# A change to a kernel

A Trainium2 kernel in raw Bass. Each change is traced through the code before it is run; then its result is given, and at the end why.

## The inputs

From the reference program:

~~~python
kernel_name = 'mk_hybrid_d1_jaxref_r8_97f304'
~~~

The reference program's inputs, by name, type and shape:

~~~text
L0_attn_a_x: float32 [4, 1024, 128]
L0_attn_a_Wqkv: float32 [128, 384]
L0_attn_a_Wo: float32 [128, 128]
L0_attn_a_bo: float32 [128]
L0_attn_b_Wq: float32 [128, 1024]
L0_attn_b_Wk: float32 [128, 1024]
L0_attn_b_Wv: float32 [128, 1024]
L0_attn_b_Wo: float32 [1024, 128]
L0_attn_b_bo: float32 [128]
L0_attn_b_rel_pos_bias: float32 [16, 128]
L0_ffn_w_gate: int32 [384, 128]
L0_ffn_w_up: int32 [384, 128]
L0_ffn_w_down: int32 [128, 384]
~~~

## The kernel

This version passes the check below. Parts that the changes do not touch are left out, as marked.

~~~python
import numpy as np
import concourse.bass as bass
from concourse import mybir
from concourse.alu_op_type import AluOpType as ALU
from contextlib import ExitStack
F32 = mybir.dt.float32
BF16 = mybir.dt.bfloat16
I32 = mybir.dt.int32
ACT = mybir.ActivationFunctionType
AX = mybir.AxisListType
ds = bass.ds
P = 128
B, T, D = 4, 1024, 128
NT = B * T // P
CH = 512
NC = B * T // CH
TPC = CH // P
NQ = T // P
HEADS = 16
HD_A = D // HEADS
HD_B = 64
HID = 384
NH = HID // P
EPS = 1e-5
W_SCALE = float(np.float32(1.0 / 127.0))
LOW = -3.0e38
RANGE = 128
LROW = 3 * RANGE
G4 = 4
UNITS = B * HEADS // G4
NPROD = 9
ROW_M = NPROD * HD_A
ROWS = 96
VW = HD_A + 1
VU = NQ * G4 * VW
PAIRS = HEADS // 2
ITERS = B * PAIRS
def tok_tiles(x):
    return x.rearrange("b (n p) d -> p (b n) d", p=P)
def rope_tables():
    half = HD_A // 2
    inv = (np.float32(1.0) / np.power(np.float32(10000.0), np.arange(half, dtype=np.float32) / np.float32(half))).astype(np.float32)
    ang = (np.arange(T, dtype=np.float32)[:, None] * inv[None, :]).astype(np.float32)
    both = np.stack([np.cos(ang.astype(np.float64)), np.sin(ang.astype(np.float64))])
    return np.ascontiguousarray(np.repeat(both, 2, axis=-1).transpose(0, 2, 1)).astype(np.float32)
# ... lines 46 to 59 stand in the diff
        lrow = sb("bias_rows", [HEADS, LROW])
        stat = sb("stat", [P, TPC, 6])
        mv = sb("mean_var", [P, TPC, 2])
# ... lines 63 to 75 stand in the diff
        lrow_ready, lrow_stored = sem("lrow_ready"), sem("lrow_stored")
        stats_done, aggr_done, var_ready, rstd_ready = sem("stats_done"), sem("aggr_done"), sem("var_ready"), sem("rstd_ready")
        xn_ready, xn_T, xnT_ready = sem("xn_ready"), sem("xn_T"), sem("xnT_ready")
# ... lines 79 to 95 stand in the diff
                sp.dma_start(relrow[:, :], rel).then_inc(rel_loaded, 16)
# ... lines 97 to 158 stand in the diff
                        dst = vb[:, u * VU:u * VU + TPC * G4 * VW].rearrange("p (t j w) -> p t j w", t=TPC, j=G4)[:, :, :, 0:HD_A]
# ... lines 160 to 178 stand in the diff
                    wait_alone(dve, stats_done, n + 1, g.seen_dve)
                    for t in range(TPC):
                        ins = dve.bn_aggr(mv[:, t, :], stat[:, t, :])
                    ins.then_inc(aggr_done, 1)
                    dve.wait_ge(aggr_done, n + 1)
# ... lines 184 to 247 stand in the diff
          ([(5, 4, 1, 0), (7, 4, 3, 1)], [(0, 1, 1, 2, 5), (1, 1, 3, 2, 7)])]
BEFORE += [([(qt, 0, TPC, 0)], [(0, 1, TPC, 1, qt)]) for qt in range(TPC, NQ)]
FIRST_PASS = DIAGONALS + BEFORE
KINDS = 3
SECOND_PASS = [(qc, kt, max(0, kt * P - qc * CH)) for qc in range(T // CH) for kt in range((qc + 1) * TPC)]
STEPS = len(SECOND_PASS)
DIAG_STEPS = [s for s, (qc, kt, _) in enumerate(SECOND_PASS) if kt >= qc * TPC]
TILES = G4 * len(FIRST_PASS)
# ... lines 256 to 268 left out
PLACES = interleave()
EARLY = PLACES[-1][1]
def rope_attention(nc, g):
# ... lines 272 to 278 stand in the diff
        m_all = sb("row_max_joined", [P, G4 * NQ])
        mneg = sb("neg_max_parts", [P, 3, G4 * NQ], BF16)
        mrest = sb("max_rest", [P, G4 * NQ])
        mrow = sb("max_rows", [3 * G4 * NQ, P], BF16)
# ... lines 283 to 291 stand in the diff
        mx_set, diag_zeroed = sem("mx_set"), sem("diag_zeroed")
        v_unit, s2_done, exp_done, pv_done = sem("v_unit"), sem("s2_done"), sem("exp_done"), sem("pv_done")
        o_cleared, o_out, o_T, o_in, o_rden, o_norm = (
            sem("o_cleared"), sem("o_out"), sem("o_T"), sem("o_in"), sem("o_rden"), sem("o_norm"))
        bank = lambda n, k=1: g.ps[:, n * CH:(n + k) * CH]
# ... lines 297 to 301 left out
        def q_side(i):
            return stack[i][:, 0, :, :]
        def k_side(i):
            return stack[i][:, 1, :, :]
# ... lines 306 to 328 stand in the diff
                def half(u, i, ahead):
# ... lines 330 to 336 stand in the diff
                    for k in range(3):
                        half(v * 3 + (k + 1), (k + 1) % 3, True)
                half(UNITS - 3, (UNITS - 3) % 3, True)
                half(UNITS - 2, (UNITS - 2) % 3, True)
                for i in range(3):
# ... lines 342 to 349 stand in the diff
                        for x in range(2):
                            wait_alone(pool, exp_done, u * (2 * STEPS) + (2 * s + x + 1), g.seen_pool)
                            block_ = pt[s % 3][:, 2 * x:2 * x + 2, off:off + P]
                            pool.affine_select(out=block_, in_=block_, compare_op=ALU.is_ge, fill=0.0, base=0,
                                               pattern=[[0, 2], [1, P]], channel_multiplier=-1).then_inc(diag_zeroed, 1)
# ... lines 355 to 358 left out
                def normalise(u, n, qc):
                    wait_alone(pool, o_rden, n + 1, g.seen_pool)
                    first = (u // 4) * (NQ * D) + (u % 4) * (G4 * HD_A) + qc * (TPC * D)
                    out = g.O[:, ds(first, TPC * D)].rearrange("p (t c) -> p t c", t=TPC)[:, :, 0:G4 * HD_A]
                    pool.tensor_tensor(out.rearrange("p t (j d) -> p t j d", j=G4), o_raw[:, :, :, 0:HD_A],
                                       rden[:, :, :].unsqueeze(3).broadcast_to([P, TPC, G4, HD_A]), ALU.mult).then_inc(o_norm, 1)
# ... lines 365 to 369 left out
            def _(act):
                def values(u, i):
                    act.wait_ge(pv_done, STEPS * (u - 2) if not isinstance(u, int) else max(0, STEPS * (u - 2)))
                    act.copy(vu[i][:, :, :, :].rearrange("p t j w -> p (t j w)"), g.V[:, ds(u * VU, VU)]).then_inc(v_unit, 1)
                def o_back(n):
# ... lines 375 to 377 left out
                    act.copy(o_raw[:, :, :, :], psX.rearrange("p (t j w) -> p t j w", t=TPC, j=G4)[:, :, :, 0:VW]).then_inc(o_in, 1)
                def o_evac(n, pv):
# ... lines 380 to 382 left out
                    act.copy(oT[:, :], psO).then_inc(o_out, 1)
                def half(u, i, first, ahead):
                    if ahead:
                        values(u + 1, (i + 1) % 3)
                    for s, (qc, kt, off) in enumerate(SECOND_PASS):
                        for x in range(2):
# ... lines 389 to 391 left out
                            act.activation(pt[s % 3][:, 2 * x:2 * x + 2, off:CH], psS[x][:, :, off:CH], ACT.Exp,
                                           scale=float(HD_A) ** -0.5).then_inc(exp_done, 1)
# ... lines 394 to 403 left out
                def max_row(u):
                    act.wait_ge(m_T, u + 1)
                    act.wait_ge(m_loaded, 16 * u)
                    act.copy(mrow[:, :], psX[0:3 * G4 * NQ, 0:P // 2].bitcast(BF16)).then_inc(m_row, 1)
                act.copy(vu[0][:, :, :, :].rearrange("p t j w -> p (t j w)"), g.V[:, 0:VU]).then_inc(v_unit, 1)
# ... lines 409 to 419 left out
            def _(dve):
                def banks(u, lo, hi):
                    for n in range(lo, hi):
                        h, (_, reductions) = n // len(FIRST_PASS), FIRST_PASS[n % len(FIRST_PASS)]
                        dve.wait_ge(p1_done, u * TILES + (n + 1))
                        for col, tiles, w, kind, qt in reductions:
                            src = ps1[n % 2][:, col * P:(col + tiles * w) * P].rearrange("p (t k) -> p t k", t=tiles)
                            ins = dve.reduce_max(mx[:, kind, h, qt:qt + tiles], src, AX.X)
                        ins.then_inc(p1_max, 1)
                def split_max(u):
                    dve.wait_ge(p1_max, TILES * (u + 1))
                    dve.reduce_max(m_all[:, :], mx[:, :, :, :].rearrange("p k h q -> p (h q) k"), AX.X).then_inc(joined, 1)
# ... lines 432 to 435 left out
                    dve.tensor_scalar(mneg[:, 0, :], m, -1.0, None, ALU.mult).then_inc(mneg1, 1)
                    dve.wait_ge(mneg1, u + 1)
                    dve.scalar_tensor_tensor(mrest[:, :], m, -1.0, mneg[:, 0, :], ALU.mult, ALU.subtract).then_inc(mrest1, 1)
# ... lines 439 to 441 left out
                    dve.tensor_tensor(mneg[:, 2, :], mrest[:, :], mneg[:, 1, :], ALU.subtract).then_inc(mneg3, 1)
# ... lines 443 to 457 left out
                dve.memset(mx[:, :, :, :], LOW).then_inc(mx_set, 1)
# ... lines 459 to 472 left out
            def _(pe):
                def loaded(i, n):
                    pe.wait_ge(st_loaded[i], n * (16 * 19))
# ... lines 476 to 518 left out
                def max_transposed(u):
# ... lines 520 to 522 left out
                    pe.transpose(psX[0:3 * G4 * NQ, 0:P // 2].bitcast(BF16), mneg[:, :, :].rearrange("p s n -> p (s n)"), g.identb[:, :]).then_inc(m_T, 1)
                def half(u, i, first, ahead=True, after=True, filled=0):
                    pe.wait_ge(m_loaded, 16 * (u + 1))
                    for s in range(STEPS):
                        for slot in range(SLOTS_1):
                            if slot < 2:
                                scores2(u, i, s, slot, first)
                            elif s > 0:
                                weighted(u, i, s - 1, first)
                            elif not first:
# ... lines 533 to 535 left out
                            elif after and s >= LATER:
# ... lines 537 to 539 left out
                        if s == 1 and not first:
                            o_transposed(u * 2 - 1, lambda: pe.wait_ge(m_row, u + 1))
                        if s == TPC + 1:
# ... lines 543 to 550 stand in the diff
                scores1(0, 0, 0, TILES)
                max_transposed(0)
                loaded(1, 1)
                scores1(1, 1, 0, EARLY)
                half(0, 0, True, filled=1)
                with pe.Fori(0, (UNITS - 4) // 3) as v:
                    for k in range(3):
                        half(v * 3 + (k + 1), (k + 1) % 3, False, filled=v + ((k + 3) // 3 + 1))
                half(UNITS - 3, (UNITS - 3) % 3, False, filled=(UNITS - 1) // 3 + 1)
                half(UNITS - 2, (UNITS - 2) % 3, False, True, False)
                half(UNITS - 1, (UNITS - 1) % 3, False, False, False)
                weighted(UNITS - 1, (UNITS - 1) % 3, STEPS - 1, False)
                o_transposed(2 * UNITS - 1, lambda: pe.wait_ge(o_in, 2 * UNITS - 1))
def ffn(nc, g, second, out):
    with ExitStack() as c:
        tag = "2" if second else "1"
        sb = lambda name, shape, dt=F32: c.enter_context(nc.sbuf_tensor(name + tag, shape, dt))
        sem = lambda name: g.ctx.enter_context(nc.semaphore(name + tag))
# ... lines 569 to 582 left out
        xnT = sb("f_xnT", [P, CH])
# ... lines 584 to 587 left out
        att_loaded, att_T, attT_ready, added_mm, xb_ready = (
            sem("att_loaded"), sem("att_T"), sem("attT_ready"), sem("added_mm"), sem("xb_ready"))
        xc_ready, stats_done, aggr_done, var_ready, rstd_ready, xn_ready = (
            sem("xc_ready"), sem("f_stats"), sem("f_aggr"), sem("f_var"), sem("f_rstd"), sem("f_xn"))
        xn_T, xnT_ready, gate_mm, up_mm, silu_done, h_ready = (
            sem("f_xn_T"), sem("f_xnT"), sem("gate_mm"), sem("up_mm"), sem("silu_done"), sem("h_ready"))
        y_mm, y_ready, y_T, x2_ready, x_kept = sem("y_mm"), sem("y_ready"), sem("y_T"), sem("x2_ready"), sem("x_kept")
        stats2_done, aggr2_done, var2_ready, rstd2_ready, xe_ready, xe_T, xeT_ready = (
            sem("e_stats"), sem("e_aggr"), sem("e_var"), sem("e_rstd"), sem("e_xn"), sem("e_T"), sem("e_xnT"))
        bank = lambda n: g.ps[:, n * CH:(n + 1) * CH]
        psG, psU = [bank(0), bank(1)], [bank(2), bank(3)]
        psY, psF, psA, psT = bank(4), bank(5), bank(6), bank(7)
# ... lines 600 to 602 left out
        def run(eng, front, body):
            front(0, 0)
            body(0, 0, True, True)
            with eng.Fori(0, (NC - 2) // 2) as v:
                for k in range(2):
                    body(v * 2 + (k + 1), (k + 1) % 2, False, True)
            body(NC - 1, (NC - 1) % 2, False, False)
        with nc.Block() as block:
            @block.sync
            def _(sp):
                def load(n):
                    sp.wait_ge(att_T, n)
                    src = g.yT if second else g.O
                    sp.dma_start(att[:, :], src[:, ds(n * CH, CH)]).then_inc(att_loaded, 16)
                def keep(n):
                    sp.wait_ge(x2_ready, n + 1)
                    if second:
                        dst = tok_tiles(out)[:, ds(n * TPC, TPC), :]
                        sp.dma_start(dst, x2[:, :, :]).then_inc(x_kept, 16)
                    else:
                        sp.dma_start(g.X[:, ds(n * TPC, TPC), :], x2[:, :, :]).then_inc(x_kept, 16)
# ... lines 624 to 628 left out
                sp.wait_ge(x_kept, 16 * NC)
            @block.gpsimd
            def _(pool):
                def front(n, i):
                    pool.wait_ge(xc_ready, n)
                    pool.tensor_tensor(xb[:, :, :], g.X[:, ds(n * TPC, TPC), :],
                                       bias[:, :].unsqueeze(1).broadcast_to([P, TPC, P]), ALU.add).then_inc(xb_ready, 1)
                    pool.wait_ge(var_ready, n + 1)
                    pool.tensor_tensor(rstd[:, :], ve[:, :], g.expo[:, :], ALU.pow).then_inc(rstd_ready, 1)
                def body(n, i, first, ahead):
                    if ahead:
                        front(n + 1, 1 - i)
                    if not second:
                        pool.wait_ge(var2_ready, n + 1)
                        pool.tensor_tensor(rstd2[:, :], ve2[:, :], g.expo[:, :], ALU.pow).then_inc(rstd2_ready, 1)
                run(pool, front, body)
            @block.scalar
            def _(act):
# ... lines 647 to 660 left out
                def body(n, i, first, ahead):
                    for j in range(NH):
                        act.wait_ge(gate_mm, n * NH + (j + 1))
                        if not (first and j < 2):
                            act.wait_ge(h_ready, n * NH + (j - 1 if j else 0))
                        act.activation(gate[:, j % 2, :], psG[j % 2], ACT.Silu).then_inc(silu_done, 1)
                    if ahead:
                        front_a(n + 1)
                    if not second and not first:
                        tail(n - 1)
                    act.wait_ge(y_mm, n + 1)
                    act.copy(y[:, :], psY).then_inc(y_ready, 1)
                    if ahead:
                        front_b(n + 1)
# ... lines 675 to 678 left out
            def _(dve):
                def stats(n, x, st, m, v, s1, s2, s3):
                    for t in range(TPC):
                        ins = dve.bn_stats(st[:, t, :], x[:, t, :])
                    ins.then_inc(s1, 1)
                    wait_alone(dve, s1, n + 1, g.seen_dve)
                    for t in range(TPC):
                        ins = dve.bn_aggr(m[:, t, :], st[:, t, :])
                    ins.then_inc(s2, 1)
                    dve.wait_ge(s2, n + 1)
                    dve.tensor_scalar_add(v[:, :], m[:, :, 1], EPS).then_inc(s3, 1)
                def norm(dst, x, m, r, done):
                    for t in range(TPC):
                        ins = dve.tensor_scalar(dst[:, t, :], x[:, t, :], m[:, t, 0:1], r[:, t:t + 1], ALU.subtract, ALU.mult)
                    ins.then_inc(done, 1)
# ... lines 694 to 710 left out
                def body(n, i, first, ahead):
# ... lines 712 to 735 left out
            def _(pe):
                def front_a(n, first):
                    pe.wait_ge(att_loaded, 16 * (n + 1))
                    dst = psA if second else psF
# ... lines 740 to 769 left out
                def body(n, i, first, ahead):
# ... lines 771 to 808 left out
def bias_attention(nc, g, wq, wk, wv, wo):
    with ExitStack() as c:
        sb = lambda name, shape, dt=F32: c.enter_context(nc.sbuf_tensor(name, shape, dt))
        sem = lambda name: g.ctx.enter_context(nc.semaphore(name))
        w3 = sb("w_pair", [P, 3, P])
        wo_p = sb("wo_pair", [P, P])
        nat = sb("pair_parts", [P, 6, T], BF16)
        rest = sb("pair_rest", [P, 2, CH])
        stack = [sb(f"pair_stack{i}", [P, 2, 5, T], BF16) for i in range(2)]
# ... lines 818 to 827 left out
        w_loaded, wo_loaded = sem("b_w_loaded"), sem("b_wo_loaded")
        st_loaded = [sem(f"b_st_loaded{i}") for i in range(2)]
# ... lines 830 to 832 left out
        p1_ready, rest_ready, p2_ready, p3_ready, vT_ready = (
# ... lines 834 to 839 left out
        psT = [g.ps[:, 2 * T:2 * T + CH], g.ps[:, 2 * T + CH:3 * T]]
# ... lines 841 to 850 left out
        def run(eng, body):
            body(0, 0, True, True)
            with eng.Fori(0, (ITERS - 2) // 2) as n:
                for k in range(2):
                    body(n * 2 + (k + 1), (k + 1) % 2, False, True)
            body(ITERS - 1, (ITERS - 1) % 2, False, False)
        with nc.Block() as block:
            @block.sync
            def _(sp):
# ... lines 860 to 869 left out
                def gather(par, q_side):
                    for h in range(2):
                        rows = slice(HD_B * h, HD_B * (h + 1))
# ... lines 873 to 877 left out
                        for dst, part, n in copies:
                            src = nat[rows, part, :] if n == 1 else nat[rows, part:part + n, :]
# ... lines 880 to 886 left out
                def body(i, par, first, ahead):
                    if not ahead:
                        return
                    if not first:
                        sp.wait_ge(max_done, i * TILES2)
                        sp.wait_ge(s_done, i * TILES2)
                    load_band(i + 1, 1 - par)
                    next_pair(i + 1, 1 - par, jobs_before(i))
                    load_w(i + 2)
                    if not first:
                        sp.wait_ge(job_mm, jobs_before(i) + JOBS + 2)
                        load_wo(i)
# ... lines 899 to 912 left out
            def _(pool):
                def third(i, k):
                    pool.wait_ge(p2_ready, i * 4 + (k + 1))
                    x, half = k // 2, k % 2
                    pool.tensor_tensor(nat[:, 3 * x + 2, half * CH:(half + 1) * CH], rest[:, half, :],
                                       nat[:, 3 * x + 1, half * CH:(half + 1) * CH], ALU.subtract).then_inc(p3_ready, 1)
# ... lines 919 to 924 left out
                def body(i, par, first, ahead):
                    for t in range(NQ):
                        if t + 1 < NQ or ahead:
                            divide(i * TILES2 + 2 * (t + 1), t + 1)
                        if ahead and t < 2:
                            third(i + 1, 2 * t)
                            third(i + 1, 2 * t + 1)
# ... lines 932 to 938 left out
            def _(act):
# ... lines 940 to 970 left out
                def body(i, par, first, ahead):
                    base = jobs_before(i)
                    for t in range(NQ):
                        ks = (2 * t, 2 * t + 1) if ahead and t < 3 else (None, None)
                        if ks[0] is not None:
                            job_out(i + 1, ks[0], base)
                        evac(i, t, 0)
                        if t + 2 < NQ or ahead:
                            exponent(i * TILES2 + 2 * (t + 2), t + 2, 0)
                        if ks[1] is not None:
                            job_out(i + 1, ks[1], base)
                        evac(i, t, 1)
                        if t + 2 < NQ or ahead:
                            exponent(i * TILES2 + (2 * (t + 2) + 1), t + 2, 1)
# ... lines 985 to 991 left out
            def _(dve):
# ... lines 993 to 1035 left out
                def body(i, par, first, ahead):
                    base = jobs_before(i)
# ... lines 1038 to 1077 left out
            def _(pe):
# ... lines 1079 to 1108 left out
                def transposed(i, t, h, first):
                    pe.wait_ge(norm_done, i * TILES2 + (2 * t + h + 1))
                    for q in range(GROUPS[t]):
                        n = GROUPS_BEFORE[t] + h * GROUPS[t] + q
                        if not (first and n < 2):
                            pe.wait_ge(t_out[n % 2], i * (NG // 2) + n // 2)
                        for b in range(q * GROUP, min(ORDER[t] + 1, (q + 1) * GROUP)):
                            ins = pe.transpose(psT[n % 2][:, (b % GROUP) * P:(b % GROUP + 1) * P], sc[:, t % SLOTS, h, b * P:(b + 1) * P], g.identf[:, :])
                        ins.then_inc(t_done, 1)
# ... lines 1118 to 1129 left out
                def body(i, par, first, ahead):
                    base = jobs_before(i)
                    for t in range(NQ):
                        if ahead and t + 2 == NQ:
                            pe.wait_ge(st_loaded[1 - par], stacks(i + 1))
# ... lines 1135 to 1152 left out
                pe.wait_ge(st_loaded[0], 12 * 16)
# ... lines 1154 to 1160 left out
def build(nc, x, wqkv, wo_a, bo_a, wq, wk, wv, wo_b, bo_b, rel, w_gate, w_up, w_down, out):
    with ExitStack() as ctx:
        class g:
            pass
        g.ctx = ctx
        g.seen_dve = ctx.enter_context(nc.semaphore("seen_dve"))
        g.seen_pool = ctx.enter_context(nc.semaphore("seen_pool"))
        g.consts = ctx.enter_context(nc.semaphore("consts"))
        sb = lambda name, shape, dt=F32: ctx.enter_context(nc.sbuf_tensor(name, shape, dt))
        g.ps = ctx.enter_context(nc.psum_tensor("ps", [P, 8 * CH], F32))
        g.X = sb("x_stream", [P, NT, P])
        g.identf = sb("identf", [P, P])
        g.identb = sb("identb", [P, P], BF16)
        g.expo = sb("minus_half", [P, TPC])
        g.wgT = sb("w_gateT", [P, HID])
        g.wuT = sb("w_upT", [P, HID])
        g.wdT = sb("w_downT", [P, HID])
# ... lines 1178 to 1183 stand in the diff
        g.lrep_flat = lrep
        tables = nc.inline_tensor(rope_tables(), "rope_tables").ap()
        g.yT = sb("att_bT", [P, B * T])
        with ExitStack() as c1:
            g.xnT = c1.enter_context(nc.sbuf_tensor("x_normT", [P, B * T], F32))
            with ExitStack() as c2:
                g.O = c2.enter_context(nc.sbuf_tensor("att_a", [P, NT * D + D - G4 * HD_A], F32))
                with ExitStack() as c3:
                    sb = lambda name, shape, dt=F32: c3.enter_context(nc.sbuf_tensor(name, shape, dt))
# ... lines 1193 to 1198 stand in the diff
            bias_attention(nc, g, wq, wk, wv, wo_b)
        ffn(nc, g, True, out)
_NAMES = ["L0_attn_a_x", "L0_attn_a_Wqkv", "L0_attn_a_Wo", "L0_attn_a_bo", "L0_attn_b_Wq", "L0_attn_b_Wk", "L0_attn_b_Wv",
          "L0_attn_b_Wo", "L0_attn_b_bo", "L0_attn_b_rel_pos_bias", "L0_ffn_w_gate", "L0_ffn_w_up", "L0_ffn_w_down"]
def kernel(**inputs):
# ... lines 1204 to 1211 left out
    out = nc.dram_tensor("out", (B, T, D), F32, kind="ExternalOutput").ap()
# ... lines 1213 to 1215 left out
~~~

## The check

Each version is built for the chip and then run in the instruction-level simulator with its race detector on. The run must end, and the outputs must be finite and agree with the reference within bounds. A version can fail by a data race, a semaphore race, a deadlock, NaN or inf, wrong values, a read of memory that it has not written, or a refusal by the build. The simulator fills memory that was never written with NaN and refuses most reads of bytes that still belong to an earlier tile.

## Change 1, to the kernel above

~~~diff
--- before.py
+++ after.py
@@ -46,14 +46,26 @@
 def wait_alone(eng, sem, value, seen):
     eng.wait_ge(sem, value)
     eng.sem_inc(seen, 1)
+def load_stack(sp, g, u, i):
+    rows = (u // 4) * T
+    for qp in range(3):
+        src = g.qs[qp, 0, ds((u % 4) * (G4 * HD_A), G4 * HD_A), ds(rows, T)].rearrange("(h d) t -> d h t", d=HD_A)
+        for kp in range(3):
+            r = (qp * 3 + kp) * HD_A
+            sp.dma_start(g.stack[i][r:r + HD_A, 0, :, :], src).then_inc(g.st_loaded[i], 16)
+    for kp in range(3):
+        src = g.qs[kp, 1, ds((u % 4) * (G4 * HD_A), G4 * HD_A), ds(rows, T)].rearrange("(h d) t -> d h t", d=HD_A)
+        for qp in range(3):
+            r = (qp * 3 + kp) * HD_A
+            sp.dma_start(g.stack[i][r:r + HD_A, 1, :, :], src).then_inc(g.st_loaded[i], 16)
+    sp.dma_start(g.stack[i][ROW_M:ROW_M + 3, 0, :, :], g.zero_one[:, 0, :, :]).then_inc(g.st_loaded[i], 16)
 def prepare(nc, g, x, wqkv, rel, w_gate, w_up, w_down, wo_a, bo_a, bo_b, tables):
     with ExitStack() as c:
         sb = lambda name, shape, dt=F32: c.enter_context(nc.sbuf_tensor(name, shape, dt))
         sem = lambda name: g.ctx.enter_context(nc.semaphore(name))
         w3 = sb("w_qkv", [P, 3, P])
         wrot = sb("w_rot", [P, 2, P])
-        cos = sb("cos", [P, T])
-        sin = sb("sin", [P, T])
+        cos, sin = g.O[:, 0:T], g.O[:, T:2 * T]
         wi = sb("w_int", [P, 3, HID], I32)
         wf = sb("w_float", [P, 3, HID])
         relrow = sb("rel_rows", [HEADS, RANGE])
@@ -63,13 +75,14 @@
         ve = sb("var_eps", [P, TPC])
         rstd = sb("rstd", [P, TPC])
         xn = sb("xn", [P, TPC, P])
-        xnT = sb("xnT", [P, CH])
+        xnT = [sb(f"xnT{i}", [P, CH]) for i in range(2)]
         tc = sb("times_cos", [P, 2, CH])
         tsn = sb("times_sin", [P, 2, CH])
         qk = sb("qk_roped", [P, 2, CH])
         rest = sb("qk_rest", [P, 2, CH])
-        parts = sb("qk_parts", [P, 3, 2, CH], BF16)
-        x_loaded, w_loaded, tab_loaded = sem("x_loaded"), sem("w_loaded"), sem("tab_loaded")
+        parts = [sb(f"qk_parts{i}", [P, 3, 2, CH], BF16) for i in range(2)]
+        x_loaded = [sem(f"x_loaded{i}") for i in range(3)]
+        w_loaded, tab_loaded = sem("w_loaded"), sem("tab_loaded")
         int_loaded, rel_loaded, later_loaded = sem("int_loaded"), sem("rel_loaded"), sem("later_loaded")
         zeroed, consts, ones_set = sem("zeroed"), g.consts, sem("ones_set")
         rot_ready, wf_ready, ffn_T, ffn_stored = sem("rot_ready"), sem("wf_ready"), sem("ffn_T"), sem("ffn_stored")
@@ -79,17 +92,31 @@
         qk_mm, v_mm, v_stored = sem("qk_mm"), sem("v_mm"), sem("v_stored")
         rope_read, q_ready, p1_ready, rest_ready, p2_ready, split_done = (
             sem("rope_read"), sem("q_ready"), sem("p1_ready"), sem("rest_ready"), sem("p2_ready"), sem("split_done"))
-        parts_stored = sem("parts_stored")
+        parts_stored = [sem(f"parts_stored{i}") for i in range(2)]
         psT = g.ps[:, 0:CH]
         psV = g.ps[:, CH:2 * CH]
-        psM = g.ps[:, 2 * CH:4 * CH]
-        psR = g.ps[:, 4 * CH:6 * CH]
+        psQ = [g.ps[:, (2 + j) * CH:(3 + j) * CH] for j in range(4)]
         psW = g.ps[:, 6 * CH:8 * CH]
+        def run(eng, body, between=lambda n: None):
+            for n in range(2):
+                body(n, n % 2)
+                between(n)
+            with eng.Fori(0, (NC - 4) // 2) as m:
+                for k in range(2):
+                    body(m * 2 + (k + 2), k % 2)
+            body(NC - 2, 0)
+            body(NC - 1, 1)
+        def known(n, least):
+            return isinstance(n, int) and n < least
+        def is_last(n):
+            return isinstance(n, int) and n == NC - 1
         with nc.Block() as block:
             @block.sync
             def _(sp):
-                for b in range(B):
-                    sp.dma_start(g.X[:, b * NQ:(b + 1) * NQ, :], tok_tiles(x)[:, b * NQ:(b + 1) * NQ, :]).then_inc(x_loaded, 16)
+                for n in range(2):
+                    sp.dma_start(g.X[:, n * TPC:(n + 1) * TPC, :], tok_tiles(x)[:, n * TPC:(n + 1) * TPC, :]).then_inc(x_loaded[n], 16)
+                for b in range(1, B):
+                    sp.dma_start(g.X[:, b * NQ:(b + 1) * NQ, :], tok_tiles(x)[:, b * NQ:(b + 1) * NQ, :]).then_inc(x_loaded[2], 16)
                 for n, w in enumerate((w_gate, w_up)):
                     sp.dma_start(wi[:, n, :].rearrange("p (t d) -> p t d", t=NH), w.rearrange("(t p) d -> p t d", p=P)).then_inc(int_loaded, 16)
                 sp.dma_start(wi[:, 2, :], w_down).then_inc(int_loaded, 16)
@@ -97,62 +124,89 @@
                 sp.dma_start(g.wo_a[:, :], wo_a).then_inc(later_loaded, 16)
                 for dst, src in ((g.bo_a, bo_a), (g.bo_b, bo_b)):
                     sp.dma_start(dst[:, :], bass.AP(src.tensor, src.offset, [[0, P], [1, P]])).then_inc(later_loaded, 16)
-                sp.wait_ge(lrow_ready, 3)
-                sp.dma_start(g.lrep, lrow[:, :].unsqueeze(1).broadcast_to([HEADS, P, LROW])).then_inc(lrow_stored, 16)
-                with sp.Fori(0, NC) as n:
+                def store(n, par):
                     sp.wait_ge(split_done, n + 1)
                     sp.dma_start(g.qs.rearrange("s k p t -> p (s k) t")[:, :, ds(n * CH, CH)],
-                                 parts[:, :, :, :].rearrange("p s k t -> p (s k) t")).then_inc(parts_stored, 16)
-                sp.wait_ge(parts_stored, 16 * NC)
+                                 parts[par][:, :, :, :].rearrange("p s k t -> p (s k) t")).then_inc(parts_stored[par], 16)
+                def between(n):
+                    if n == 0:
+                        sp.wait_ge(lrow_ready, 3)
+                        sp.dma_start(g.lrep, lrow[:, :].unsqueeze(1).broadcast_to([HEADS, P, LROW])).then_inc(lrow_stored, 16)
+                    else:
+                        for par in range(2):
+                            sp.wait_ge(parts_stored[par], 16)
+                        sp.wait_ge(g.st_zeroed, 3)
+                        sp.wait_ge(g.zero_one_set, 2)
+                        for i in range(3):
+                            sp.dma_start(g.stack[i][ROW_M:ROW_M + 3, 1, :, :], g.zero_one[:, 1, :, :]).then_inc(g.ones_in, 16)
+                        load_stack(sp, g, 0, 0)
+                run(sp, store, between)
+                for par in range(2):
+                    sp.wait_ge(parts_stored[par], 16 * NC // 2)
                 sp.wait_ge(lrow_stored, 16)
                 sp.wait_ge(later_loaded, 48)
             @block.gpsimd
             def _(pool):
                 pool.memset(g.identf[:, :], 0.0).then_inc(zeroed, 1)
-                pool.memset(g.identb[:, :], 0.0).then_inc(zeroed, 1)
                 pool.memset(g.expo[:, :], -0.5).then_inc(zeroed, 1)
-                pool.wait_ge(zeroed, 3)
-                for m in (g.identf, g.identb):
-                    pool.affine_select(out=m[:, :], in_=m[:, :], compare_op=ALU.not_equal, fill=1.0, base=0,
-                                       pattern=[[-1, P]], channel_multiplier=1).then_inc(consts, 1)
-                pool.memset(g.maskq[:, :], 0.0).then_inc(zeroed, 1)
-                pool.memset(g.zero_one[:, 0, :, :], 0.0).then_inc(zeroed, 1)
-                pool.memset(g.zero_one[:, 1, :, :], 1.0).then_inc(zeroed, 1)
-                pool.memset(g.V[:, :], 1.0).then_inc(ones_set, 1)
-                pool.wait_ge(zeroed, 6)
-                pool.affine_select(out=g.maskq[:, :], in_=g.maskq[:, :], compare_op=ALU.is_ge, fill=LOW, base=0,
-                                   pattern=[[0, TPC], [-1, P]], channel_multiplier=1).then_inc(consts, 1)
+                pool.wait_ge(zeroed, 2)
+                pool.affine_select(out=g.identf[:, :], in_=g.identf[:, :], compare_op=ALU.not_equal, fill=1.0, base=0,
+                                   pattern=[[-1, P]], channel_multiplier=1).then_inc(consts, 1)
                 def rstd_of(n):
                     pool.wait_ge(var_ready, n + 1)
                     pool.tensor_tensor(rstd[:, :], ve[:, :], g.expo[:, :], ALU.pow).then_inc(rstd_ready, 1)
                 def rope_sum(n):
-                    pool.wait_ge(rope_read, n + 1)
-                    pool.wait_ge(split_done, n)
-                    pool.tensor_tensor(qk[:, :, :], tc[:, :, :], tsn[:, :, :], ALU.add).then_inc(q_ready, 1)
+                    for k in range(2):
+                        pool.wait_ge(rope_read, n * 4 + (2 * k + 2))
+                        if not known(n, 1):
+                            pool.wait_ge(rest_ready, n)
+                        pool.tensor_tensor(qk[:, k, :], tc[:, k, :], tsn[:, k, :], ALU.add).then_inc(q_ready, 1)
+                def third(n, par):
+                    pool.wait_ge(p2_ready, n + 1)
+                    pool.tensor_tensor(parts[par][:, 2, :, :], rest[:, :, :], parts[par][:, 1, :, :], ALU.subtract).then_inc(split_done, 1)
+                def body(n, par):
+                    if not is_last(n):
+                        rstd_of(n + 1)
+                    if not known(n, 1):
+                        third(n - 1, 1 - par)
+                    rope_sum(n)
                 rstd_of(0)
-                with pool.Fori(0, NC - 1) as n:
-                    rstd_of(n + 1)
-                    rope_sum(n)
-                rope_sum(NC - 1)
+                pool.memset(g.V[:, :], 1.0).then_inc(ones_set, 1)
+                def between(n):
+                    if n == 1:
+                        return
+                    pool.memset(g.identb[:, :], 0.0).then_inc(zeroed, 1)
+                    pool.memset(g.maskq[:, :], 0.0).then_inc(zeroed, 1)
+                    pool.wait_ge(zeroed, 4)
+                    pool.affine_select(out=g.identb[:, :], in_=g.identb[:, :], compare_op=ALU.not_equal, fill=1.0, base=0,
+                                       pattern=[[-1, P]], channel_multiplier=1).then_inc(consts, 1)
+                    pool.affine_select(out=g.maskq[:, :], in_=g.maskq[:, :], compare_op=ALU.is_ge, fill=LOW, base=0,
+                                       pattern=[[0, TPC], [-1, P]], channel_multiplier=1).then_inc(consts, 1)
+                    pool.wait_ge(consts, 3)
+                    for k in range(2):
+                        pool.memset(g.zero_one[:, k, :, :], float(k)).then_inc(g.zero_one_set, 1)
+                    pool.wait_ge(g.zero_one_set, 2)
+                    for i in range(3):
+                        pool.memset(g.stack[i][64:ROWS, :, :, :].rearrange("p a h t -> p (a h t)").bitcast(F32), 0.0).then_inc(g.st_zeroed, 1)
+                    pool.wait_ge(g.st_zeroed, 3)
+                run(pool, body, between)
+                third(NC - 1, 1)
             @block.scalar
             def _(act):
                 act.dma_start(w3[:, :, :].rearrange("p k m -> p (k m)"), wqkv).then_inc(w_loaded, 16)
                 for dst, k in ((cos, 0), (sin, 1)):
-                    for h in range(HEADS):
-                        act.dma_start(dst[h * HD_A:(h + 1) * HD_A, :], tables[k, :, :]).then_inc(tab_loaded, 16)
+                    act.dma_start(dst, tables[k, :, :].unsqueeze(0).broadcast_to([HEADS, HD_A, T])).then_inc(tab_loaded, 16)
                 act.wait_ge(w_loaded, 16)
                 pairs = w3[:, 0:2, :].rearrange("p k (m two) -> p k m two", two=2)
                 rot = wrot[:, :, :].rearrange("p k (m two) -> p k m two", two=2)
                 act.mul(rot[:, :, :, 0], pairs[:, :, :, 1], -1.0)
                 act.copy(rot[:, :, :, 1], pairs[:, :, :, 0]).then_inc(rot_ready, 1)
-                for n, dst in enumerate((g.wgT, g.wuT, g.wdT)):
-                    act.wait_ge(ffn_T, n + 1)
-                    act.copy(dst[:, :], psW[:, (n % 2) * CH:(n % 2) * CH + HID]).then_inc(ffn_stored, 1)
-                act.wait_ge(ones_set, 1)
-                with act.Fori(0, NC) as n:
+                def normal_T(n, par):
                     act.wait_ge(xn_T, n + 1)
-                    act.wait_ge(v_mm, n)
-                    act.copy(xnT[:, :], psT).then_inc(xnT_ready, 1)
+                    if not known(n, 2):
+                        act.wait_ge(v_mm, n - 1)
+                    act.copy(xnT[par][:, :], psT).then_inc(xnT_ready, 1)
+                def values(n):
                     act.wait_ge(v_mm, n + 1)
                     vb = g.V[:, ds((n // 2) * (4 * VU) + (n % 2) * (TPC * G4 * VW), 3 * VU + TPC * G4 * VW)]
                     for u in range(4):
@@ -160,19 +214,38 @@
                         src = psV.rearrange("p (t u j d) -> p t u j d", t=TPC, u=4, j=G4)[:, :, u, :, :]
                         ins = act.copy(dst, src)
                     ins.then_inc(v_stored, 1)
-                    act.wait_ge(q_ready, n + 1)
-                    act.wait_ge(parts_stored, 16 * n)
-                    act.copy(parts[:, 0, :, :], qk[:, :, :]).then_inc(p1_ready, 1)
+                def first(n, par, k):
+                    act.wait_ge(q_ready, n * 2 + (k + 1))
+                    if not known(n, 2):
+                        act.wait_ge(parts_stored[par], (n // 2) * 16)
+                    act.copy(parts[par][:, 0, k, :], qk[:, k, :]).then_inc(p1_ready, 1)
+                def second(n, par):
+                    act.wait_ge(rest_ready, n + 1)
+                    act.copy(parts[par][:, 1, :, :], rest[:, :, :]).then_inc(p2_ready, 1)
+                def body(n, par):
+                    if not known(n, 1):
+                        second(n - 1, 1 - par)
+                    values(n)
+                    first(n, par, 0)
+                    if not is_last(n):
+                        normal_T(n + 1, 1 - par)
+                    first(n, par, 1)
+                def between(n):
+                    for k, dst in enumerate((g.wgT, g.wuT, g.wdT)):
+                        if (k == 2) == (n == 1):
+                            act.wait_ge(ffn_T, k + 1)
+                            act.copy(dst[:, :], psW[:, (k % 2) * CH:(k % 2) * CH + HID]).then_inc(ffn_stored, 1)
+                normal_T(0, 0)
+                act.wait_ge(ones_set, 1)
+                run(act, body, between)
+                second(NC - 1, 1)
             @block.vector
             def _(dve):
-                dve.wait_ge(int_loaded, 48)
-                dve.tensor_scalar(wf[:, :, :], wi[:, :, :], W_SCALE, None, ALU.mult).then_inc(wf_ready, 1)
-                dve.wait_ge(rel_loaded, 16)
-                dve.memset(lrow[:, 0:RANGE], 0.0).then_inc(lrow_ready, 1)
-                dve.tensor_scalar(lrow[:, RANGE:2 * RANGE], relrow[:, :], relrow[:, 0:1], None, ALU.subtract).then_inc(lrow_ready, 1)
-                dve.memset(lrow[:, 2 * RANGE:LROW], LOW).then_inc(lrow_ready, 1)
-                dve.wait_ge(x_loaded, 64)
                 def stats(n):
+                    if known(n, 2):
+                        dve.wait_ge(x_loaded[n], 16)
+                    elif isinstance(n, int) and n == 2:
+                        dve.wait_ge(x_loaded[2], 16 * (B - 1))
                     for t in range(TPC):
                         ins = dve.bn_stats(stat[:, t, :], g.X[:, ds(n * TPC + t, 1), :].rearrange("p a d -> p (a d)"))
                     ins.then_inc(stats_done, 1)
@@ -184,64 +257,86 @@
                     dve.tensor_scalar_add(ve[:, :], mv[:, :, 1], EPS).then_inc(var_ready, 1)
                 def norm(n):
                     dve.wait_ge(rstd_ready, n + 1)
-                    dve.wait_ge(xn_T, n)
+                    if not known(n, 1):
+                        dve.wait_ge(xn_T, n)
                     for t in range(TPC):
                         ins = dve.tensor_scalar(xn[:, t, :], g.X[:, ds(n * TPC + t, 1), :].rearrange("p a d -> p (a d)"),
                                                 mv[:, t, 0:1], rstd[:, t:t + 1], ALU.subtract, ALU.mult)
                     ins.then_inc(xn_ready, 1)
                 def rope(n):
-                    dve.wait_ge(qk_mm, n + 1)
-                    dve.wait_ge(q_ready, n)
-                    for k in range(2):
-                        dve.tensor_tensor(tc[:, k, :], psM[:, k * CH:(k + 1) * CH], cos[:, ds((n % 2) * CH, CH)], ALU.mult)
-                    for k in range(2):
-                        ins = dve.tensor_tensor(tsn[:, k, :], psR[:, k * CH:(k + 1) * CH], sin[:, ds((n % 2) * CH, CH)], ALU.mult)
-                    ins.then_inc(rope_read, 1)
-                def split(n):
-                    dve.wait_ge(p1_ready, n + 1)
-                    dve.tensor_tensor(rest[:, :, :], qk[:, :, :], parts[:, 0, :, :], ALU.subtract).then_inc(rest_ready, 1)
-                    dve.wait_ge(rest_ready, n + 1)
-                    dve.tensor_copy(parts[:, 1, :, :], rest[:, :, :]).then_inc(p2_ready, 1)
-                    dve.wait_ge(p2_ready, n + 1)
-                    dve.tensor_tensor(parts[:, 2, :, :], rest[:, :, :], parts[:, 1, :, :], ALU.subtract).then_inc(split_done, 1)
+                    for j in range(4):
+                        dve.wait_ge(qk_mm, n * 4 + (j + 1))
+                        if not known(n, 1):
+                            dve.wait_ge(q_ready, n * 2 + (j // 2 - 1))
+                        dst, table = ((tc, cos), (tsn, sin))[j % 2]
+                        dve.tensor_tensor(dst[:, j // 2, :], psQ[j], table[:, ds((n % 2) * CH, CH)], ALU.mult).then_inc(rope_read, 1)
+                def split(n, par):
+                    dve.wait_ge(p1_ready, n * 2 + 2)
+                    if not known(n, 1):
+                        dve.wait_ge(split_done, n)
+                    dve.tensor_tensor(rest[:, :, :], qk[:, :, :], parts[par][:, 0, :, :], ALU.subtract).then_inc(rest_ready, 1)
+                def body(n, par):
+                    if not is_last(n):
+                        stats(n + 1)
+                    if not known(n, 1):
+                        split(n - 1, 1 - par)
+                    rope(n)
+                    if not is_last(n):
+                        norm(n + 1)
+                def between(n):
+                    if n == 1:
+                        return
+                    dve.wait_ge(rel_loaded, 16)
+                    dve.memset(lrow[:, 0:RANGE], 0.0).then_inc(lrow_ready, 1)
+                    dve.tensor_scalar(lrow[:, RANGE:2 * RANGE], relrow[:, :], relrow[:, 0:1], None, ALU.subtract).then_inc(lrow_ready, 1)
+                    dve.memset(lrow[:, 2 * RANGE:LROW], LOW).then_inc(lrow_ready, 1)
                 stats(0)
                 norm(0)
-                dve.wait_ge(tab_loaded, 2 * 16 * HEADS)
-                with dve.Fori(0, NC - 1) as n:
-                    stats(n + 1)
-                    rope(n)
-                    norm(n + 1)
-                    split(n)
-                rope(NC - 1)
-                split(NC - 1)
+                dve.wait_ge(int_loaded, 48)
+                dve.tensor_scalar(wf[:, :, :], wi[:, :, :], W_SCALE, None, ALU.mult).then_inc(wf_ready, 1)
+                dve.wait_ge(tab_loaded, 32)
+                run(dve, body, between)
+                split(NC - 1, 1)
             @block.tensor
             def _(pe):
-                pe.wait_ge(consts, 2)
-                pe.wait_ge(wf_ready, 1)
-                for n in range(3):
-                    if n == 2:
-                        pe.wait_ge(ffn_stored, 1)
-                    for t in range(NH):
-                        ins = pe.transpose(psW[:, (n % 2) * CH + t * P:(n % 2) * CH + (t + 1) * P], wf[:, n, t * P:(t + 1) * P], g.identf[:, :])
-                    ins.then_inc(ffn_T, 1)
-                pe.wait_ge(rot_ready, 1)
-                with pe.Fori(0, NC) as n:
+                def transposed(n):
                     pe.wait_ge(xn_ready, n + 1)
-                    pe.wait_ge(xnT_ready, n)
+                    if not known(n, 1):
+                        pe.wait_ge(xnT_ready, n)
                     for t in range(TPC):
                         ins = pe.transpose(psT[:, t * P:(t + 1) * P], xn[:, t, :], g.identf[:, :])
                     ins.then_inc(xn_T, 1)
+                def rotary(n, par):
                     pe.wait_ge(xnT_ready, n + 1)
-                    pe.wait_ge(rope_read, n)
-                    for k in range(2):
-                        pe.matmul(psM[:, k * CH:(k + 1) * CH], w3[:, k, :], xnT[:, :], start=True, stop=True)
-                    for k in range(2):
-                        ins = pe.matmul(psR[:, k * CH:(k + 1) * CH], wrot[:, k, :], xnT[:, :], start=True, stop=True)
-                    ins.then_inc(qk_mm, 1)
-                    pe.wait_ge(v_stored, n)
-                    for t in range(TPC):
-                        ins = pe.matmul(psV[:, t * P:(t + 1) * P], xnT[:, t * P:(t + 1) * P], w3[:, 2, :], start=True, stop=True)
+                    for j in range(4):
+                        if not known(n, 1):
+                            pe.wait_ge(rope_read, n * 4 + (j - 3))
+                        w = (w3, wrot)[j % 2]
+                        pe.matmul(psQ[j], w[:, j // 2, :], xnT[par][:, :], start=True, stop=True).then_inc(qk_mm, 1)
+                def values(n, par):
+                    if not known(n, 1):
+                        pe.wait_ge(v_stored, n)
+                    for t in range(TPC):
+                        ins = pe.matmul(psV[:, t * P:(t + 1) * P], xnT[par][:, t * P:(t + 1) * P], w3[:, 2, :], start=True, stop=True)
                     ins.then_inc(v_mm, 1)
+                def body(n, par):
+                    rotary(n, par)
+                    values(n, par)
+                    if not is_last(n):
+                        transposed(n + 1)
+                def between(n):
+                    for k in range(3):
+                        if (k == 2) == (n == 1):
+                            if k == 2:
+                                pe.wait_ge(ffn_stored, 1)
+                            for t in range(NH):
+                                ins = pe.transpose(psW[:, (k % 2) * CH + t * P:(k % 2) * CH + (t + 1) * P], wf[:, k, t * P:(t + 1) * P], g.identf[:, :])
+                            ins.then_inc(ffn_T, 1)
+                pe.wait_ge(consts, 1)
+                transposed(0)
+                pe.wait_ge(rot_ready, 1)
+                pe.wait_ge(wf_ready, 1)
+                run(pe, body, between)
 DIAGONALS = [([(qt, qt, 1, qt % TPC) for qt in range(lo, lo + TPC)], [(0, TPC, 1, 0, lo)]) for lo in (0, TPC)]
 BEFORE = [([(1, 0, 1, 0), (3, 0, 3, 1)], [(0, 1, 1, 1, 1), (1, 1, 3, 1, 3)]),
           ([(2, 0, 2, 0), (6, 4, 2, 2)], [(0, 1, 2, 1, 2), (2, 1, 2, 2, 6)]),
@@ -272,7 +367,7 @@
     with ExitStack() as c:
         sb = lambda name, shape, dt=F32: c.enter_context(nc.sbuf_tensor(name, shape, dt))
         sem = lambda name: g.ctx.enter_context(nc.semaphore(name))
-        stack = [sb(f"stack{i}", [ROWS, 2, G4, T], BF16) for i in range(3)]
+        stack = g.stack
         vu = [sb(f"v_unit{i}", [P, NQ, G4, VW]) for i in range(3)]
         pt = [sb(f"probs{i}", [P, G4, CH]) for i in range(3)]
         mx = sb("row_max", [P, KINDS, G4, NQ])
@@ -283,9 +378,7 @@
         oT = sb("oT", [P, CH])
         o_raw = sb("o_raw", [P, TPC, G4, VW])
         rden = sb("rden", [P, TPC, G4])
-        st_zeroed = sem("st_zeroed")
-        ones_in = sem("ones_in")
-        st_loaded = [sem(f"st_loaded{i}") for i in range(3)]
+        st_loaded = g.st_loaded
         p1_done, p1_max = sem("p1_done"), sem("p1_max")
         joined, mneg1, mrest1, mneg2, mneg3, m_T, m_row, m_loaded = (
             sem("max_joined"), sem("mneg1"), sem("mrest1"), sem("mneg2"), sem("mneg3"), sem("m_T"), sem("m_row"), sem("m_loaded"))
@@ -306,23 +399,8 @@
         with nc.Block() as block:
             @block.sync
             def _(sp):
-                def load(u, i):
-                    rows = (u // 4) * T
-                    for qp in range(3):
-                        src = g.qs[qp, 0, ds((u % 4) * (G4 * HD_A), G4 * HD_A), ds(rows, T)].rearrange("(h d) t -> d h t", d=HD_A)
-                        for kp in range(3):
-                            r = (qp * 3 + kp) * HD_A
-                            sp.dma_start(stack[i][r:r + HD_A, 0, :, :], src).then_inc(st_loaded[i], 16)
-                    for kp in range(3):
-                        src = g.qs[kp, 1, ds((u % 4) * (G4 * HD_A), G4 * HD_A), ds(rows, T)].rearrange("(h d) t -> d h t", d=HD_A)
-                        for qp in range(3):
-                            r = (qp * 3 + kp) * HD_A
-                            sp.dma_start(stack[i][r:r + HD_A, 1, :, :], src).then_inc(st_loaded[i], 16)
-                    sp.dma_start(q_side(i)[ROW_M:ROW_M + 3, :, :], g.zero_one[:, 0, :, :]).then_inc(st_loaded[i], 16)
-                sp.wait_ge(st_zeroed, 3)
-                for i in range(3):
-                    sp.dma_start(k_side(i)[ROW_M:ROW_M + 3, :, :], g.zero_one[:, 1, :, :]).then_inc(ones_in, 16)
-                    load(i, i)
+                for i in range(1, 3):
+                    load_stack(sp, g, i, i)
                 def max_rows(u, i):
                     sp.wait_ge(m_row, u + 1)
                     sp.dma_start(q_side(i)[ROW_M:ROW_M + 3, :, :], mrow[:, :]).then_inc(m_loaded, 16)
@@ -330,7 +408,7 @@
                     if ahead:
                         max_rows(u + 1, (i + 1) % 3)
                     sp.wait_ge(s2_done, 2 * STEPS * (u + 1))
-                    load((u + 3) % UNITS, i)
+                    load_stack(sp, g, (u + 3) % UNITS, i)
                 max_rows(0, 0)
                 half(0, 0, True)
                 with sp.Fori(0, (UNITS - 4) // 3) as v:
@@ -342,8 +420,6 @@
                     sp.wait_ge(st_loaded[i], 16 * 19 * len([u for u in range(UNITS + 2) if u % 3 == i]))
             @block.gpsimd
             def _(pool):
-                for i in range(3):
-                    pool.memset(stack[i][64:ROWS, :, :, :].rearrange("p a h t -> p (a h t)").bitcast(F32), 0.0).then_inc(st_zeroed, 1)
                 def zero_above(u, first):
                     for n, s in enumerate(DIAG_STEPS):
                         off = SECOND_PASS[s][2]
@@ -543,8 +619,8 @@
                             o_transposed(u * 2, (lambda: pe.wait_ge(m_row, u + 1)) if first else (lambda: pe.wait_ge(o_in, u * 2)))
                         if ahead and s == MAX_T:
                             max_transposed(u + 1)
-                pe.wait_ge(ones_in, 48)
-                pe.wait_ge(st_zeroed, 3)
+                pe.wait_ge(g.ones_in, 48)
+                pe.wait_ge(g.st_zeroed, 3)
                 pe.wait_ge(o_cleared, 1)
                 pe.wait_ge(g.consts, 3)
                 loaded(0, 1)
@@ -1178,6 +1254,10 @@
         g.wo_a = sb("wo_a", [P, P])
         g.bo_a = sb("bo_a", [P, P])
         g.bo_b = sb("bo_b", [P, P])
+        g.st_zeroed = ctx.enter_context(nc.semaphore("st_zeroed"))
+        g.zero_one_set = ctx.enter_context(nc.semaphore("zero_one_set"))
+        g.ones_in = ctx.enter_context(nc.semaphore("ones_in"))
+        g.st_loaded = [ctx.enter_context(nc.semaphore(f"st_loaded{i}")) for i in range(3)]
         g.qs = nc.dram_tensor("qk_parts_dram", (3, 2, P, B * T), BF16, kind="Internal").ap()
         lrep = nc.dram_tensor("bias_rows_dram", (HEADS * P * LROW + P,), F32, kind="Internal").ap()
         g.lrep = lrep[0:HEADS * P * LROW].rearrange("(h q n) -> h q n", h=HEADS, q=P)
@@ -1193,6 +1273,7 @@
                     g.maskq = sb("mask_query_key", [P, CH], BF16)
                     g.zero_one = sb("zero_one", [3, 2, G4, T], BF16)
                     g.V = sb("values_a", [P, UNITS * VU])
+                    g.stack = [sb(f"stack{i}", [ROWS, 2, G4, T], BF16) for i in range(3)]
                     prepare(nc, g, x, wqkv, rel, w_gate, w_up, w_down, wo_a, bo_a, bo_b, tables)
                     rope_attention(nc, g)
                 ffn(nc, g, False, out)
~~~

### Trace

1. The diff, in order.
 - `load_stack` is new. It issues 9+9+1 = 19 DMAs from `g.qs` and `g.zero_one` into `g.stack[i]`, on `g.st_loaded[i]`.
 - `cos`/`sin` become views of `g.O`. `xnT` and `parts` are doubled. `x_loaded` becomes three semaphores and `parts_stored` two. `psM`/`psR` become four banks `psQ[j]` (2..5).
 - `run`, `known` and `is_last` peel iterations 0, 1, 6 and 7.
 - SP: split x loads, stores by parity, `between`, early ones DMAs and unit 0.
 - Pool: reordered constants, `rope_sum` by half, `third`, and the stack memsets.
 - ACT: two broadcast table DMAs, `normal_T`, `values`, `first`, `second`.
 - DVE: `rope` in four pieces, `split` reduced to one subtract.
 - PE: `rotary`, `values`, `transposed`, and the FFN transposes moved into `between`.
 - `rope_attention`: stack, loads and memsets removed; waits use `g.`.
 - `build`: six semaphores, and three stacks in `c3`.

2. Does SBUF still fit while `prepare` runs? Bytes per partition:
 - Outer: X 16384, identities 768, expo 16, three FFN weights 4608, wo/bo 1536, giving 23312. With `yT` 16384 and `x_normT` 16384 it is 56080.
 - `g.O` has 4096+128-32 = 4192 columns, 16768 B, giving 72848. `maskq` 1024, `zero_one` 16384 and V 16·288·4 = 18432 give 108688. Three stacks of 16384 give 157840.
 - `prepare`: w3 1536, wrot 1024, wi and wf 9216, relrow 512, lrow 1536, statistics 160, xn 2048, xnT 4096, tc/tsn/qk/rest 16384, parts 12288. Sum 48800.
 - Total 206640 against the Trainium skill's SBUF page, about 208 KiB usable = 212992. It fits with about 6 KiB left. The `rope_attention` peak is unchanged.

3. Are the table loads legal? `dst` is [128,1024] and the source is [16,8,1024]. The kept DMA from `mrow` [96,128] into a [3,4,1024] slice already pairs unlike shapes with equal counts. Partition h·8+d gets table row d, as the old slices gave. There are two DMAs, so `tab_loaded` reaches 32, which DVE awaits. `g.O` has 4192 columns, and 2T = 2048 lies inside. `normalise` writes `g.O` only in the next Block, after DVE's `split(NC - 1, 1)`.

4. Loop values: `Fori(0, 2)` gives n = 2,3 and 4,5, then 6 and 7. Parity k%2 equals n%2 throughout. `known` is false for loop expressions, so their waits are emitted. `stats(2)` runs in peeled body(1) with an integer and waits `x_loaded[2] >= 48`, which covers all three remaining batch loads. Chunks 0 and 1 have one semaphore each.

5. Normalisation chain. `normal_T(n)` overwrites `xnT[par]`, last read by chunk n-2. It waits `v_mm >= n-1`, reached by values(n-2), whose matmuls follow rotary(n-2) on PE; matmuls complete in program order (TensorE page). `transposed(n)` waits `xnT_ready >= n`, so bank 0 has been copied. `norm(n)` waits `xn_T >= n`, so xn is free. psV is held by `v_stored >= n`. `ve` is rewritten only after `norm` saw `rstd_ready`. Closed.

6. Rope chain: could `tc` or a PSUM bank be overwritten early?
 - PE piece j of chunk n waits `rope_read >= 4n+j-3`, exactly piece j of chunk n-1. For n=2, j=0 that is 5. PE moves on to bank j+1 while DVE reads bank j, so no bank is shared.
 - The order is tc0, tsn0, tc1, tsn1. Pool half k waits 4n+2k+2: 2 and 4 at n=0.
 - DVE's overwrite waits `q_ready >= 2n-1` for j=0,1 and 2n for j=2,3, matching halves 0 and 1 of the previous chunk.
 - `w3`/`wrot` alternate with `cos`/`sin`, so each product pairs correctly.

7. Split chain. `first` fills `parts[par]` part 0 after `q_ready` 2n+1 and 2n+2. `split(n)` waits `p1_ready >= 2n+2` and writes `rest` after `split_done >= n`, so `third(n-1)` and, through `p2_ready`, `second(n-1)` have finished with it. `second` waits `rest_ready`, `third` waits `p2_ready`, and `store` waits `split_done`. This chain orders all three parts before the DMA. Pool's overwrite of `qk` waits `rest_ready >= n`; that subtract came after both ACT reads. Closed for n=0, middle n=4 and n=7.

8. Can a store and a refill of `parts` overlap? `first(n)` with n>=2 waits `parts_stored[par] >= (n//2)*16`: n=2 and 3 wait 16, n=4 waits 32, n=7 waits 48. `store(n)` cannot start before that wait, so each parity has one store in flight and no later increment can fill the count. The last total is 64 = `16 * NC // 2`.

9. Is there a cycle among the bodies? In body(n), DVE's `split(n-1)` needs ACT `first(n-1,1)`, which sits after `normal_T(n)`. That needs PE `transposed(n)` and so DVE `norm(n)`, both in body(n-1). Pool's `rstd_of(n+1)` needs DVE `stats(n+1)`, placed before any wait on Pool's later work. `third(n-1)` needs ACT `second(n-1)`, first in ACT's body(n), which needs only `split(n-1)`. `rope(n)` needs `q_ready` at most 2n, from body(n-1). The tail gives `split(7)`, `second(7)`, `third(7)`, `store(7)`. No cycle.

10. `between`. PE transposes weights 0 and 1 after body(0), and ACT copies them there. Weight 2 reuses bank 6 after `ffn_stored >= 1`. SP's between(0) waits `lrow_ready` 3, incremented by DVE's between(0). SP's between(1) needs store 1, which needs Pool's `third(1)` in body(2). Nothing on another engine waits for SP's between(1) before that; `first(2)` needs only store 0, already issued. Closed.

11. Constants. `zeroed` reaches 2 before the `identf` select and 4 before the two later selects. PE's `consts >= 1` can be met only by `identf`: the others are issued after several Pool waits and body(0). `expo` is covered by `zeroed >= 2`. `ones_set` guards V against ACT's first store. `identb` and `maskq` have no reader in the printed `prepare`.

12. Early stack load. SP waits both `parts_stored` at 16, so columns 0..1023 of `g.qs` are landed; unit 0 reads rows 0..1023 only. Later stores start at column 1024, disjoint. Rows 64..95 are zeroed (`st_zeroed` 3) before DMAs write rows 0..74, and `zero_one_set` 2 covers the source. The ones go to K side rows 72..74, the zeros to Q side, so they do not overlap.

13. The semaphores of these DMAs are not awaited before the Block ends. Do they touch reused memory? `g.stack` and `g.zero_one` live in `c3`, not in the freed `prepare` scope. PE waits `g.ones_in` 48 and `loaded(0, 1)` = 304. `max_rows(0, 0)` overwrites rows 72..74 only after `m_row`, which follows PE's wait. Units 1 and 2 load in the next Block, so the final counts remain 19 per load. Some `rope_attention` lines are left out; no printed one uses a removed name.

14. Weighing: no fault was found. The riskiest access is the load of unit 0 from `g.qs` during `prepare`, closed by `sp.wait_ge(parts_stored[par], 16)` for both parities together with `g.st_zeroed`. The next risk is space, with about 6 KiB left. The forecast is that the version passes.

Verdict before the run: it passes the check (chance of passing: 85 in 100).

### Result

The version passed the check.

## Why change 1 passed

A near version failed with a semaphore race:

~~~text
SemaphoreRace: Activation (I-338) waits for semaphore $141 parts_stored >= 16, which can be met by SP (I-65) (incremented it to 16) and also by SP (I-69) (incremented it to 32): on hardware the wait may pass after either.
~~~

From that version to this one:

~~~diff
--- before.py
+++ after.py
@@ -93,5 +93,5 @@
         rope_read, q_ready, p1_ready, rest_ready, p2_ready, split_done = (
             sem("rope_read"), sem("q_ready"), sem("p1_ready"), sem("rest_ready"), sem("p2_ready"), sem("split_done"))
-        parts_stored = sem("parts_stored")
+        parts_stored = [sem(f"parts_stored{i}") for i in range(2)]
         psT = g.ps[:, 0:CH]
         psV = g.ps[:, CH:2 * CH]
@@ -128,5 +128,5 @@
                     sp.wait_ge(split_done, n + 1)
                     sp.dma_start(g.qs.rearrange("s k p t -> p (s k) t")[:, :, ds(n * CH, CH)],
-                                 parts[par][:, :, :, :].rearrange("p s k t -> p (s k) t")).then_inc(parts_stored, 16)
+                                 parts[par][:, :, :, :].rearrange("p s k t -> p (s k) t")).then_inc(parts_stored[par], 16)
                 def between(n):
                     if n == 0:
@@ -134,5 +134,6 @@
                         sp.dma_start(g.lrep, lrow[:, :].unsqueeze(1).broadcast_to([HEADS, P, LROW])).then_inc(lrow_stored, 16)
                     else:
-                        sp.wait_ge(parts_stored, 16 * T // CH)
+                        for par in range(2):
+                            sp.wait_ge(parts_stored[par], 16)
                         sp.wait_ge(g.st_zeroed, 3)
                         sp.wait_ge(g.zero_one_set, 2)
@@ -141,5 +142,6 @@
                         load_stack(sp, g, 0, 0)
                 run(sp, store, between)
-                sp.wait_ge(parts_stored, 16 * NC)
+                for par in range(2):
+                    sp.wait_ge(parts_stored[par], 16 * NC // 2)
                 sp.wait_ge(lrow_stored, 16)
                 sp.wait_ge(later_loaded, 48)
@@ -216,5 +218,5 @@
                     act.wait_ge(q_ready, n * 2 + (k + 1))
                     if not known(n, 2):
-                        act.wait_ge(parts_stored, (n - 1) * 16)
+                        act.wait_ge(parts_stored[par], (n // 2) * 16)
                     act.copy(parts[par][:, 0, k, :], qk[:, k, :]).then_inc(p1_ready, 1)
                 def second(n, par):
~~~

The easiest place to break was the refill of the doubled `parts`. ACT must know that the store issued two chunks earlier has landed, while the store of the previous chunk may already be running.

`act.wait_ge(parts_stored[par], (n // 2) * 16)` keeps it right, because each parity has its own semaphore. At n = 2 only store 0 can have raised `parts_stored[0]`. Store 2 needs `split_done >= 3`, and that chain starts with the fill this wait holds back.

The near version used one semaphore and `act.wait_ge(parts_stored, (n - 1) * 16)`, which is 16 at n = 2. Pool runs `third(1)` before `rope_sum(2)`, so store 1 can be issued before ACT reaches that wait. The message says this: the Activation wait for `parts_stored >= 16` can be met by SP (I-65) or SP (I-69), very likely stores 0 and 1.

The deciding rule is in the message. The Trainium skill's DMA page gives the chip side: two DMAs in flight on one semaphore can fill each other's count, so each in-flight slot needs its own. A refill of `parts[0]` while store 0 still reads it is the likely harm on a chip (not run).

The kernel before change 1 had one `parts` buffer, and `act.wait_ge(parts_stored, 16 * n)` let only one store be in flight.

The trace in hindsight. Step 8 decided it: one store in flight per parity, with waits of 16 at n = 2 and 3, 32 at n = 4 and 48 at n = 7. Those recount correctly, as do the final 64 per parity, the 206640 B with about 6 KiB left, `loaded(0, 1)` = 304 and the rope waits of step 6.

Step 13 leaned partly on left-out `rope_attention` lines and said so. The result settles that doubt for the check, along with whether the build accepts the broadcast table load of step 3 and the space of step 2. It settles nothing about the chip.

To carry over. When a buffer that DMAs store from is doubled, check whether two of its stores can be in flight when the refill waits. If they can, and the wait does not count both, give each slot its own completion semaphore, with the wait counted per slot, or let only one store be in flight.
